# A change to a kernel

A Trainium2 kernel in raw Bass. Each change is traced through the code before it is run; then its result is given, and at the end why.

## The inputs

From the reference program:

~~~python
kernel_name = 'mk_lm_tower_d2_tok_ids1024_r4_1f61da'
~~~

The reference program's inputs, by name, type and shape:

~~~text
x: int32 [8, 256]
L0_tok_head_weight_proj: float32 [256, 256]
L0_tok_head_weight: float32 [256, 5002]
L0_tok_tail_weight_proj_0: float32 [256, 64]
L0_tok_tail_weight_0: float32 [64, 15000]
L0_tok_tail_weight_proj_1: float32 [256, 16]
L0_tok_tail_weight_1: float32 [16, 30000]
L0_attn_Wq: float32 [4, 256, 256]
L0_attn_bq: float32 [4, 256]
L0_attn_Wk: float32 [4, 256, 256]
L0_attn_bk: float32 [4, 256]
L0_attn_Wv: float32 [4, 256, 256]
L0_attn_bv: float32 [4, 256]
L0_attn_Wo: float32 [4, 256, 256]
L0_attn_bo: float32 [4, 256]
L0_attn_ln1_s: float32 [4, 256]
L0_attn_ln1_b: float32 [4, 256]
L0_attn_W1: float32 [4, 256, 1024]
L0_attn_b1: float32 [4, 1024]
L0_attn_W2: float32 [4, 1024, 256]
L0_attn_b2: float32 [4, 256]
L0_attn_ln2_s: float32 [4, 256]
L0_attn_ln2_b: float32 [4, 256]
L0_ffn_Ws1: float32 [256, 128]
L0_ffn_Ws2: float32 [128, 256]
L0_ffn_W1: float32 [8, 256, 128]
L0_ffn_W2: float32 [8, 128, 256]
L0_ffn_Wr: float32 [256, 8]
L1_attn_Wq: float32 [16, 16, 16]
L1_attn_Wp: float32 [256, 256]
L1_attn_bp: float32 [256]
L1_ffn_gate_weight: float32 [64, 256]
L1_ffn_e_bias: float32 [64]
L1_ffn_w1: float32 [64, 128, 256]
L1_ffn_w2: float32 [64, 256, 128]
L1_ffn_w3: float32 [64, 128, 256]
L1_ffn_shared_gate: float32 [256, 256]
L1_ffn_shared_up: float32 [256, 256]
L1_ffn_shared_down: float32 [256, 256]
~~~

## The kernel

This version passes the check below. Parts that the changes do not touch are left out, as marked.

~~~python
import numpy as np
import concourse.bass as bass
from concourse import mybir
from contextlib import ExitStack
F32 = mybir.dt.float32
BF16 = mybir.dt.bfloat16
I32 = mybir.dt.int32
U32 = mybir.dt.uint32
ALU = mybir.AluOpType
ACT = mybir.ActivationFunctionType
AX = mybir.AxisListType
P = 128
T = 2048
D = 256
KD = D // P
NT = T // P
CH = 512
NC = T // CH
TPC = CH // P
# ... lines 20 to 36 left out
    def link(self, ins):
        self.n += 1
        ins.then_inc(self.sem, 1)
        self.eng.wait_ge(self.sem, self.base + self.n)
def make_identity(nc, ident, made, eng):
    eng.memset(ident[:, :], 0.0).then_inc(made, 1)
    eng.wait_ge(made, 1)
    eng.affine_select(out=ident[:, :], in_=ident[:, :], compare_op=ALU.not_equal, fill=1.0,
                      base=0, pattern=[[-1, P]], channel_multiplier=1).then_inc(made, 1)
    eng.wait_ge(made, 2)
def normalise(dve, chain, src, stats, mv, veps, eps, veps_ready, rstd_ready, rstd_count, rstd, dst, carrier):
    n = src.shape[1]
    for j in range(n):
        last = dve.bn_stats(stats[:, j, :], src[:, j, :])
    chain.link(last)
    dve.memset(carrier[:, :], 0.0)
    for j in range(n):
        last = dve.bn_aggr(mv[:, j, :], stats[:, j, :])
    chain.link(last)
    dve.tensor_scalar(veps[:, 0:n], mv[:, 0:n, 1], eps, None, ALU.add).then_inc(veps_ready, 1)
    dve.wait_ge(rstd_ready, rstd_count)
    for j in range(n):
        last = dve.tensor_scalar(dst[:, j, :], src[:, j, :], mv[:, j, 0:1], rstd[:, j:j + 1],
                                 ALU.subtract, ALU.mult)
    return last
def embed_phase(nc, ctx0, g, a):
    ctx = ExitStack()
    with nc.cleanup_on_exit(), ctx:
        def sb(name, shape, dt=F32):
            return ctx.enter_context(nc.sbuf_tensor(name, shape, dt))
        def pb(name, shape, dt=F32):
            return ctx.enter_context(nc.psum_tensor(name, shape, dt))
# ... lines 69 to 75 left out
        stats = sb("e_stats", [P, TPC, 6])
        mv = sb("e_mv", [P, TPC, 2])
        veps = sb("e_veps", [P, TPC])
        rstd = sb("e_rstd", [P, TPC])
        mhalf = sb("e_mhalf", [P, TPC])
        xn = sb("e_xn", [P, TPC, D])
# ... lines 82 to 94 left out
        s_ve = sem("e_veps_ready")
        s_rs = sem("e_rstd_ready")
        s_xn = sem("e_xn_ready")
# ... lines 98 to 103 left out
        ident, h, XT = g["ident"], g["h"], g["XT"]
# ... lines 105 to 113 left out
        def _(pool):
            make_identity(nc, ident, s_id, pool)
            pool.memset(g["ones"][:, :], 1.0)
            pool.memset(mhalf[:, :], -0.5).then_inc(s_mh, 1)
            pool.wait_ge(s_idx, 1)
            pool.wait_ge(s_mh, 1)
            def norm(c):
                pool.wait_ge(s_ve, c + 1)
                pool.tensor_tensor(rstd[:, :], veps[:, :], mhalf[:, :], ALU.pow).then_inc(s_rs, 1)
            for c in range(NC):
# ... lines 124 to 132 left out
                if c:
                    norm(c - 1)
            norm(NC - 1)
        @block.vector
        def _(dve):
            chain = Chain(dve, s_dve)
            dve.memset(rows[:, 0:TPC, :], 0.0).then_inc(s_zero, 1)
            dve.wait_ge(s_ids, 16)
            for i in range(3):
                last = dve.tensor_scalar(idx[:, i, :], ids[:, :], float(-CUTS[i]), None, ALU.add)
            last.then_inc(s_idx, 1)
            dve.memset(rows[:, TPC:, :], 0.0).then_inc(s_zero, 1)
            for c in range(NC):
# ... lines 146 to 148 left out
                hc = h[:, c * TPC:(c + 1) * TPC, :]
                normalise(dve, chain, hc, stats, mv, veps, 1e-5, s_ve, s_rs, c + 1, rstd, xn, g["carrier"]).then_inc(s_xn, 1)
        @block.tensor
        def _(pe):
            pe.wait_ge(s_id, 2)
            def rows_transposed(t):
# ... lines 155 to 158 left out
                for k in range(3):
                    w = P if k < 2 else EW - 2 * P
                    last = pe.transpose(pT[t % 2][0:w, k * P:(k + 1) * P], rows[:, t, k * P:k * P + w], ident[:, :])
                last.then_inc(s_t, 1)
            def xn_transposed(c):
                pe.wait_ge(s_xn, c + 1)
                if c:
                    pe.wait_ge(s_xc, c)
                to_columns(pe, pX, xn, ident).then_inc(s_xt, 1)
            rows_transposed(0)
            for t in range(NT):
# ... lines 170 to 179 left out
                if t % TPC == LATE and t > TPC:
                    xn_transposed(t // TPC - 1)
            xn_transposed(NC - 1)
        @block.scalar
        def _(act):
            def xT_copied(c):
                act.wait_ge(s_xt, c + 1)
                for k in range(KD):
                    last = act.activation(XT[:, k, c * CH:(c + 1) * CH], pX[k][:, :], ACT.Copy)
                last.then_inc(s_xc, 1)
            for t in range(NT + 1):
                if t < NT:
                    act.wait_ge(s_t, t + 1)
                    if t >= 2:
                        act.wait_ge(s_y, t - 1)
                    act.activation(rowsT[:, t % 2, 0:2, :], pT[t % 2][:, 0:2 * P].rearrange("p (k q) -> p k q", k=2), ACT.Copy)
                    w = EW - 2 * P
                    act.activation(rowsT[0:w, t % 2, 2, :], pT[t % 2][0:w, 2 * P:3 * P], ACT.Copy).then_inc(s_tc, 1)
                if t:
                    act.wait_ge(s_y, t)
                    act.activation(h[:, t - 1, :], pY[(t - 1) % 2][:, 0:D], ACT.Copy, scale=SCALE_EMB).then_inc(s_h, 1)
# ... lines 201 to 206 stand in the diff
STEPS_BEFORE, LOOPS = 2, (ITEMS - 4) // NC
def products_before(s):
    return 0 if s == 0 else 4 * KD + PER_STEP * (s - 1)
def steps(eng, body):
    for s in range(STEPS_BEFORE):
        body(s, 0)
    with eng.Fori(0, LOOPS) as l:
        for s in range(STEPS_BEFORE, STEPS_BEFORE + NC):
            body(s, l)
    for s in range(STEPS_BEFORE + NC * LOOPS, ITEMS + 2):
        body(s, 0)
def blocks_phase(nc, ctx0, g, a):
    ctx = ExitStack()
    with nc.cleanup_on_exit(), ctx:
        def sb(name, shape, dt=F32):
            return ctx.enter_context(nc.sbuf_tensor(name, shape, dt))
        def pb(name, shape, dt=F32):
            return ctx.enter_context(nc.psum_tensor(name, shape, dt))
        def sem(name):
            return nc.alloc_semaphore(name)
        ident, XT = g["ident"], g["XT"]
# ... lines 228 to 254 left out
        xn = [sb(f"b_xn{i}", [P, TPC, D]) for i in range(2)]
        stats = sb("b_stats", [P, TPC, 6])
        mv = sb("b_mv", [P, TPC, 2])
        veps = sb("b_veps", [P, TPC])
        rstd = sb("b_rstd", [P, TPC])
        mhalf = sb("b_mhalf", [P, TPC])
        nil = sb("b_nil", [P, D])
        ring = [pb(f"b_ring{i}", [P, CH]) for i in range(RING)]
        pN = pb("b_pN", [P, TPC, D])
# ... lines 264 to 279 left out
        s_n = sem("b_rows_natural")
        s_nf = sem("b_pN_free")
        s_ve = sem("b_veps_ready")
        s_rs = sem("b_rstd_ready")
# ... lines 284 to 323 left out
        def _(pe):
            def body(s, l):
# ... lines 326 to 340 left out
                def qkv(j, tiles=range(KD)):
                    c = s % NC
                    for m in tiles:
                        product(KD, lambda k: wqkv[:, j, k, m * P:(m + 1) * P], lambda k: XT[:, k, c * CH:(c + 1) * CH])
                def to_rows(src, n):
                    if n:
                        pe.wait_ge(s_nf, 2 * NC * l + n)
                    for j in range(TPC):
                        for k in range(KD):
                            last = pe.transpose(pN[:, j, k * P:(k + 1) * P], src[:, k, j * P:(j + 1) * P], ident[:, :])
                    last.then_inc(s_n, 1)
                def to_columns(src, done):
                    for j in range(TPC):
                        for k in range(KD):
                            last = pe.transpose(pR[k][:, j * P:(j + 1) * P], src[:, j, k * P:(k + 1) * P], ident[:, :])
# ... lines 356 to 365 left out
                if ln1(s):
                    pe.wait_ge(s_s1, NC * l + s)
                    to_rows(s1, n)
# ... lines 369 to 371 left out
                if ln2(s):
                    pe.wait_ge(s_s2, NC * l + s - 1)
                    to_rows(s2, n)
                if s < ITEMS:
                    qkv(2, range(0, KD - 1))
                if ln1(s):
# ... lines 378 to 380 left out
                    to_columns(xn[0], s_r1)
# ... lines 382 to 390 left out
                if ln2(s):
                    pe.wait_ge(s_xn2, NC * l + s - 1)
                    pe.wait_ge(s_x1, min(ITEMS, s) + NC * l)
                    to_columns(xn[1], s_r2)
# ... lines 395 to 408 left out
        def _(act):
# ... lines 410 to 412 left out
            def body(s, l):
# ... lines 414 to 473 left out
                if ln2(s):
                    act.wait_ge(s_r2, NC * l + s - 1)
                    c = (s - 2) % NC
                    for m in range(KD):
                        last = act.activation(XT[:, m, c * CH:(c + 1) * CH], pR[m][:, :], ACT.Identity,
# ... lines 479 to 492 left out
        def _(pool):
            pool.memset(mhalf[:, :], -0.5).then_inc(s_mh, 1)
# ... lines 495 to 497 left out
            with pool.Fori(0, ITEMS) as i:
                for j in range(2):
                    pool.wait_ge(s_ve, 2 * i + j + 1)
                    pool.tensor_tensor(rstd[:, :], veps[:, :], mhalf[:, :], ALU.pow).then_inc(s_rs, 1)
# ... lines 502 to 505 left out
        def _(dve):
# ... lines 507 to 509 left out
            def body(s, l):
                chain = Chain(dve, s_dve, chain_at(s, l))
                n = norms_before(s)
                if ln1(s):
                    dve.wait_ge(s_a, NC * l + s)
                    c = (s - 1) % NC
                    dve.tensor_tensor(s1[:, :, :], a2[:, :, :], XT[:, :, c * CH:(c + 1) * CH], ALU.add).then_inc(s_s1, 1)
                if ln2(s):
                    dve.wait_ge(s_ff, KD * (NC * l + s - 1))
                    c = (s - 2) % NC
                    dve.tensor_tensor(s2[:, :, :], ffo[:, :, :], X1T[:, :, c * CH:(c + 1) * CH], ALU.add).then_inc(s_s2, 1)
                if ln1(s):
                    n += 1
                    dve.wait_ge(s_n, 2 * NC * l + n)
                    last = normalise(dve, chain, pN, stats, mv, veps, 1e-6, s_ve, s_rs, 2 * NC * l + n, rstd, xn[0], g["carrier"])
# ... lines 525 to 527 left out
                if ln2(s):
                    n += 1
                    dve.wait_ge(s_n, 2 * NC * l + n)
                    last = normalise(dve, chain, pN, stats, mv, veps, 1e-6, s_ve, s_rs, 2 * NC * l + n, rstd, xn[1], g["carrier"])
# ... lines 532 to 534 left out
                if s < ITEMS:
                    dve.wait_ge(s_qkv, NC * l + s + 1)
                    chain.link(dve.tensor_scalar(em1[:, :, :, :], eqk[:, :, :, :], -1.0, None, ALU.add))
                    for m in range(KD):
                        for b in range(2):
                            o = slice(b * SEQ, (b + 1) * SEQ)
                            last = dve.scalar_tensor_tensor(K[:, m, o], em1[:, 1, m, o], 1.0, rqk[:, 1, m, o],
                                                            ALU.add, ALU.add, accum_out=ksum[:, 2 * m + b:2 * m + b + 1])
                    last = dve.scalar_tensor_tensor(Q[:, :, :], em1[:, 0, :, :], 1.0, rqk[:, 0, :, :], ALU.add, ALU.add)
                    chain.link(last)
                    for m in range(KD):
                        for b in range(2):
                            o = slice(b * SEQ, (b + 1) * SEQ)
                            dve.scalar_tensor_tensor(g["junk"][:, 2 * m + b, :], K[:, m, o], 1.0, vv[:, m, o], ALU.mult, ALU.mult,
                                                     accum_out=kv[:, 2 * m + b:2 * m + b + 1])
                            last = dve.tensor_scalar(den[:, m, o], Q[:, m, o], ksum[:, 2 * m + b:2 * m + b + 1], 1e-6,
                                                     ALU.mult, ALU.add)
                    chain.link(last)
                    chain.link(dve.reciprocal(rec[:, :, :], den[:, :, :]))
                    for m in range(KD):
                        for b in range(2):
                            o = slice(b * SEQ, (b + 1) * SEQ)
                            last = dve.scalar_tensor_tensor(mix[:, m, o], Q[:, m, o], kv[:, 2 * m + b:2 * m + b + 1],
                                                            rec[:, m, o], ALU.mult, ALU.mult)
                    last.then_inc(s_mix, 1)
                    chain.n += 1
                    dve.sem_inc(s_dve, 1)
                want = 2 * ln1(s) + 2 * ln2(s) + 5 * (s < ITEMS)
                assert chain.n == want, (s, chain.n, want)
            steps(dve, body)
def to_rows(pe, out, src, col, ident):
    for j in range(TPC):
        for k in range(KD):
            last = pe.transpose(out[:, j, k * P:(k + 1) * P], src[:, k, col + j * P:col + (j + 1) * P], ident[:, :])
    return last
def to_columns(pe, out, src, ident):
    for j in range(TPC):
        for k in range(KD):
            last = pe.transpose(out[k][:, j * P:(j + 1) * P], src[:, j, k * P:(k + 1) * P], ident[:, :])
    return last
EXPERTS0 = 8
def shared0_phase(nc, ctx0, g, a):
    ctx = ExitStack()
    with ctx:
        def sb(name, shape, dt=F32):
            return ctx.enter_context(nc.sbuf_tensor(name, shape, dt))
        def pb(name, shape, dt=F32):
            return ctx.enter_context(nc.psum_tensor(name, shape, dt))
        def sem(name):
            return ctx.enter_context(nc.semaphore(name))
        ident, h, XT, prob = g["ident"], g["h"], g["XT"], g["prob"]
# ... lines 586 to 596 stand in the diff
        top = sb("f_top", [P, TPC, 8])
        gap = sb("f_gap", [P, TPC])
        egap = sb("f_egap", [P, TPC])
        tot = sb("f_tot", [P, TPC])
        rw = sb("f_rw", [P, TPC])
        whole = sb("f_whole", [P, TPC])
        most = sb("f_most", [P, 1])
        pN = pb("f_pN", [P, TPC, D])
        pR = [pb(f"f_pR{i}", [P, CH]) for i in range(KD)]
        pL = pb("f_pL", [P, 512])
        pH = pb("f_pH", [P, CH])
# ... lines 608 to 610 left out
        s_n = sem("f_rows_natural")
        s_nr = sem("f_rows_added")
        s_ve = sem("f_veps_ready")
        s_rs = sem("f_rstd_ready")
        s_xn = sem("f_xn_ready")
        s_r = sem("f_xn_transposed")
# ... lines 617 to 619 left out
        s_sq = sem("f_square_ready")
# ... lines 621 to 624 left out
        s_d = sem("f_down_done")
        s_ha = sem("f_h_added")
        s_dve = sem("f_dve_steps")
        s_mo = sem("f_most_ready")
        s_c = sem("f_count_done")
        block = ctx.enter_context(nc.Block())
        @block.sync
        def _(sp):
            sp.dma_start(ws1[:, :, :], a["ws1"].rearrange("(k p) n -> p k n", p=P)).then_inc(s_w, 16)
            sp.dma_start(ws2[:, :], a["ws2"]).then_inc(s_w, 16)
# ... lines 635 to 649 stand in the diff
                if c:
                    pe.wait_ge(s_re, c)
                for k in range(KD):
                    last = pe.matmul(pH[:, :], ws1[:, k, :], XT[:, k, c * CH:(c + 1) * CH], start=(k == 0), stop=(k == KD - 1))
                last.then_inc(s_h1, 1)
                if c:
                    pe.wait_ge(s_lr, c)
                for j in range(TPC):
                    for k in range(KD):
# ... lines 659 to 664 stand in the diff
                for j in range(TPC):
                    last = pe.matmul(pD[:, j, :], act2[:, j * P:(j + 1) * P], ws2[:, :], start=True, stop=True)
                last.then_inc(s_d, 1)
            pe.wait_ge(s_mo, 1)
# ... lines 669 to 690 stand in the diff
            for c in range(NC):
                hc = h[:, c * TPC:(c + 1) * TPC, :]
# ... lines 693 to 701 stand in the diff
                for j in range(TPC):
                    last = dve.max(top[:, j, :], pL[:, j * EXPERTS0:(j + 1) * EXPERTS0])
                chain.link(last)
                dve.tensor_tensor(gap[:, :], top[:, :, 1], top[:, :, 0], ALU.subtract).then_inc(s_gap, 1)
                dve.wait_ge(s_eg, c + 1)
                chain.link(dve.tensor_scalar(tot[:, :], egap[:, :], 1.0, None, ALU.add))
                chain.link(dve.reciprocal(rw[:, :], tot[:, :]))
                chain.link(dve.tensor_scalar(whole[:, :], rw[:, :], 1.0, None, ALU.is_ge))
                for j in range(TPC):
                    last = dve.tensor_scalar(prob[:, c * TPC + j, :], pL[:, j * EXPERTS0:(j + 1) * EXPERTS0],
                                             top[:, j, 0:1], whole[:, j:j + 1], ALU.is_equal, ALU.mult)
                last.then_inc(s_lr, 1)
                dve.wait_ge(s_d, c + 1)
                dve.tensor_tensor(hc, hc, pD[:, :, :], ALU.add).then_inc(s_ha, 1)
            dve.wait_ge(s_lr, NC)
            dve.tensor_reduce(most[:, :], prob[:, :, :], AX.XY, ALU.max).then_inc(s_mo, 1)
            dve.wait_ge(s_c, 1)
# ... lines 719 to 721 left out
def routed0_phase(nc, ctx0, g, a):
    ctx = ExitStack()
    with ctx:
        def sb(name, shape, dt=F32):
            return ctx.enter_context(nc.sbuf_tensor(name, shape, dt))
        def sem(name):
            return ctx.enter_context(nc.semaphore(name))
        h, XT, prob, flag = g["h"], g["XT"], g["prob"], g["routed"]
# ... lines 730 to 739 left out
        s_sq = sem("r_square_ready")
# ... lines 741 to 754 left out
        def _(pe):
            any_routed = pe.value_load(flag[0:1, 0:1], min_val=0, max_val=P)
            with pe.If(any_routed > 0):
                pe.sem_inc(s_d, 1)
                with pe.Fori(0, EXPERTS0) as e:
                    pe.wait_ge(s_w, 32 * e + 32)
                    for c in range(NC):
                        for k in range(KD):
                            last = pe.matmul(pH[:, :], w1[:, k, :], XT[:, k, c * CH:(c + 1) * CH], start=(k == 0), stop=(k == KD - 1))
                        last.then_inc(s_h1, 1)
                        pe.wait_ge(s_sq, NC * e + c + 1)
# ... lines 766 to 780 left out
        def _(dve):
            any_routed = dve.value_load(flag[0:1, 0:1], min_val=0, max_val=P)
            with dve.If(any_routed > 0):
                dve.sem_inc(s_ha, 1)
                with dve.Fori(0, EXPERTS0) as e:
                    dve.tensor_copy(pe_col[:, :], prob[:, :, bass.ds(e, 1)]).then_inc(s_pr, 1)
                    dve.wait_ge(s_pr, e + 1)
                    for c in range(NC):
                        dve.wait_ge(s_re, NC * e + c + 1)
                        dve.tensor_tensor(act2[:, :], relu[:, :], relu[:, :], ALU.mult).then_inc(s_sq, 1)
                        dve.wait_ge(s_d, NC * e + c + 2)
                        for j in range(TPC):
                            t = c * TPC + j
                            last = dve.scalar_tensor_tensor(h[:, t, :], pD[:, j, :], pe_col[:, t:t + 1], h[:, t, :],
                                                            ALU.mult, ALU.add)
# ... lines 796 to 805 left out
HW = P // QUAD
PACKS = 3
def queries_phase(nc, ctx0, g, a):
    ctx = ExitStack()
    with ctx:
        def sb(name, shape, dt=F32):
            return ctx.enter_context(nc.sbuf_tensor(name, shape, dt))
        def pb(name, shape, dt=F32):
            return ctx.enter_context(nc.psum_tensor(name, shape, dt))
        def sem(name):
# ... lines 816 to 826 stand in the diff
        rest = sb("q_rest", [P, KD, CH])
        pR = [pb(f"q_pR{i}", [P, CH]) for i in range(KD)]
        pQ = [pb(f"q_pQ{i}", [P, CH]) for i in range(KD)]
        pN = [pb(f"q_pN{i}", [P, 2, D]) for i in range(2)]
        s_z = sem("q_weights_zeroed")
        s_w = sem("q_weights_loaded")
        s_c = sem("q_constants_made")
        s_dve = sem("q_dve_steps")
        s_ve = sem("q_veps_ready")
        s_rs = sem("q_rstd_ready")
        s_xn = sem("q_xn_ready")
        s_r = sem("q_xn_transposed")
        s_x = sem("q_xT_ready")
        s_q = sem("q_projected")
        s_n = sem("q_rows_projected")
# ... lines 842 to 852 left out
                p0 = hd % 8 * DH
                sp.dma_start(wq[p0:p0 + DH, hd // 8, p0:p0 + DH], a["wq1"][hd]).then_inc(s_w, 16)
            for c in range(NC):
                sp.wait_ge(s_p3, c + 1)
                for i in range(SPLIT):
                    sp.dma_start(g["qparts"][i].rearrange("(k p) t -> p k t", p=P)[:, :, c * CH:(c + 1) * CH],
                                 part[:, c % 2, i, :, :]).then_inc(s_st[c % 2], 16)
            for i in range(2):
                sp.wait_ge(s_st[i], 16 * SPLIT * NC // 2)
        @block.gpsimd
# ... lines 863 to 886 stand in the diff
                for k in range(KD):
                    last = pe.matmul(pQ[k][:, :], wq[:, k, :], xT[:, c % 2, k, :], start=True, stop=True)
                last.then_inc(s_q, 1)
                if c:
                    pe.wait_ge(s_ne, c)
                for j in range(TPC):
                    for k in range(KD):
# ... lines 894 to 906 stand in the diff
                for k in range(KD):
                    last = act.activation(part[:, c % 2, 0, k, :], pQ[k][:, :], ACT.Copy)
# ... lines 909 to 929 stand in the diff
                for k in range(KD):
                    last = dve.tensor_tensor(rest[:, k, :], pQ[k][:, :], part[:, c % 2, 0, k, :], ALU.subtract)
                last.then_inc(s_r1, 1)
                dve.wait_ge(s_n, c + 1)
                for i in range(2):
                    last = dve.tensor_copy(qn[:, c * TPC + 2 * i:c * TPC + 2 * i + 2, :, :],
                                           pN[i][:, :, :].rearrange("p a (h d) -> p a h d", d=DH))
                last.then_inc(s_ne, 1)
                dve.wait_ge(s_p2, c + 1)
                dve.wait_ge(s_r1, c + 1)
                dve.tensor_tensor(part[:, c % 2, 2, :, :], rest[:, :, :], part[:, c % 2, 1, :, :], ALU.subtract).then_inc(s_p3, 1)
            dve.wait_ge(s_ne, NC)
def attention_phase(nc, ctx0, g, a):
    ctx = ExitStack()
    with ctx:
        def sb(name, shape, dt=F32):
            return ctx.enter_context(nc.sbuf_tensor(name, shape, dt))
        def pb(name, shape, dt=F32):
            return ctx.enter_context(nc.psum_tensor(name, shape, dt))
        def sem(name):
            return ctx.enter_context(nc.semaphore(name))
        ident, h, qn, sel = g["ident"], g["h"], g["qn"], g["sel"]
# ... lines 952 to 981 left out
        s_nr = sem("a_max_parts_ready")
# ... lines 983 to 989 left out
        s_r = sem("a_quad_transposed")
# ... lines 991 to 1028 left out
        def _(pe):
# ... lines 1030 to 1041 left out
            def maxima_transposed(i, l):
                pe.wait_ge(s_nr, 3 * (PACKS * l + i) + 3)
# ... lines 1044 to 1069 left out
            def quad_transposed(i, l, k):
# ... lines 1071 to 1073 left out
                for nt in range(NTS):
                    last = pe.transpose(pR[:, nt, :], OT[:, k % 2, nt * P:(nt + 1) * P], ident[:, :])
                last.then_inc(s_r, 1)
            def y_transposed(i, l):
                pe.wait_ge(s_y, QUADS * (PACKS * l + i + 1) + 1)
                pe.wait_ge(s_nte, min(i + 2, SEQS) if isinstance(l, int) else PACKS * l + i + 2)
                for nt in range(NTS):
                    for k in range(KD):
                        last = pe.transpose(pC[:, k, nt * P:(nt + 1) * P], y[:, nt, k * P:(k + 1) * P], ident[:, :])
# ... lines 1083 to 1120 left out
        def _(act):
# ... lines 1122 to 1127 left out
            def quad_copied(i, l, k):
                n = QUADS * (PACKS * l + i) + k
                act.wait_ge(s_o, QUAD * (n + 1) + 4)
                act.wait_ge(s_r, n + 1)
# ... lines 1132 to 1154 left out
        def _(dve):
# ... lines 1156 to 1158 left out
            def split(i, l):
# ... lines 1160 to 1163 left out
                dve.tensor_copy(npart[:, :, 0:HEADS], nmax[:, :, :]).then_inc(s_nr, 1)
                dve.wait_ge(s_nr, 3 * n + 1)
                dve.tensor_tensor(nrest[:, :, :], nmax[:, :, :], npart[:, :, 0:HEADS], ALU.subtract).then_inc(s_sp, 1)
                dve.wait_ge(s_sp, n + 1)
                dve.tensor_copy(npart[:, :, HEADS:2 * HEADS], nrest[:, :, :]).then_inc(s_nr, 1)
                dve.wait_ge(s_nr, 3 * n + 2)
                dve.tensor_tensor(npart[:, :, 2 * HEADS:SPLIT * HEADS], nrest[:, :, :], npart[:, :, HEADS:2 * HEADS], ALU.subtract)\
                    .then_inc(s_nr, 1)
            def divide(i, l, k):
                n = QUADS * (PACKS * l + i) + k
                quad = pR[:, :, :].rearrange("p t (g c) -> p t g c", c=HW)
                dve.wait_ge(s_r, n + 3)
# ... lines 1176 to 1179 left out
                dve.tensor_tensor(y[:, :, k * QUAD * DH:(k + 1) * QUAD * DH].rearrange("p t (g d) -> p t g d", d=DH),
                                  quad[:, :, :, 0:DH], rrec[:, k, :, :].unsqueeze(3).to_broadcast([P, NTS, QUAD, DH]), ALU.mult)\
                    .then_inc(s_y, 1)
            def add(i, l):
# ... lines 1184 to 1186 left out
                dve.tensor_tensor(rows, rows, pH[:, :, :], ALU.add).then_inc(s_h, 1)
            def body(i, l):
                for hd in range(HEADS):
# ... lines 1190 to 1199 left out
                    if i and hd == 9:
                        add(i - 1, l)
            dve.wait_ge(s_one, 4)
            dve.sem_inc(s_y, 1)
            for i in range(2):
                dve.sem_inc(s_r, 1)
# ... lines 1206 to 1212 left out
            add(SEQS - 1, 0)
# ... lines 1214 to 1228 left out
def router_phase(nc, ctx0, g, a):
    ctx = ExitStack()
    with ctx:
        def sb(name, shape, dt=F32):
            return ctx.enter_context(nc.sbuf_tensor(name, shape, dt))
        def pb(name, shape, dt=F32):
            return ctx.enter_context(nc.psum_tensor(name, shape, dt))
        def sem(name):
            return ctx.enter_context(nc.semaphore(name))
        ident, h, idx, ones_b, before = (g[n] for n in ("ident", "h", "idx", "ones_b", "before"))
# ... lines 1239 to 1243 left out
        hc = sb("m_hc", [P, TPC, D])
        stats = sb("m_stats", [P, NT, 6])
        mv = sb("m_mv", [P, NT, 2])
        veps = sb("m_veps", [P, NT])
        rstd = sb("m_rstd", [P, NT])
        mhalf = sb("m_mhalf", [P, NT])
        mvc = sb("m_mvc", [P, TPC, 2])
        rstdc = sb("m_rstdc", [P, TPC])
        xn = sb("m_xn", [P, TPC, D])
# ... lines 1253 to 1302 left out
        s_c = sem("m_constants_made")
        s_cc = sem("m_constants_cast")
        s_dve = sem("m_dve_steps")
        s_ve = sem("m_veps_ready")
        s_rs = sem("m_rstd_ready")
        s_xn = sem("m_xn_ready")
        s_xd = sem("m_rows_stored")
        s_r = sem("m_xn_transposed")
# ... lines 1311 to 1334 left out
        def _(sp):
# ... lines 1336 to 1343 left out
            with sp.Fori(0, NC) as l:
                sp.wait_ge(s_xn, l + 1)
                sp.dma_start(g["xrows"][bass.ds(l * CH, CH), :].rearrange("(j p) d -> p j d", p=P), xn[:, :, :]).then_inc(s_xd, 16)
# ... lines 1347 to 1349 left out
        def _(pool):
            pool.memset(zeros[:, :], 0.0).then_inc(s_z, 1)
            pool.memset(mhalf[:, :], -0.5).then_inc(s_c, 1)
            pool.memset(ones_b[:, :], 1.0).then_inc(s_c, 1)
            pool.memset(before[:, :], 1.0).then_inc(s_c, 1)
            pool.memset(lower[:, :, :], 1.0).then_inc(s_c, 1)
            pool.wait_ge(s_c, 4)
            pool.affine_select(out=before[:, :], in_=before[:, :], compare_op=ALU.is_gt, fill=0.0, base=0,
                               pattern=[[1, P]], channel_multiplier=-1).then_inc(s_c, 1)
            pool.affine_select(out=lower[:, :, :], in_=lower[:, :, :], compare_op=ALU.is_gt, fill=0.0, base=0,
                               pattern=[[1, NG], [-1, NG]], channel_multiplier=0).then_inc(s_c, 1)
            pool.iota(first_i[:, :], [[CAP, NEXP]], base=1, channel_multiplier=0).then_inc(s_c, 1)
            pool.iota(tok_i[:, :], [[P, NT]], base=0, channel_multiplier=1).then_inc(s_c, 1)
            pool.wait_ge(s_zd, 16)
            pool.wait_ge(s_cc, 2)
            pool.wait_ge(s_ve, 1)
            pool.tensor_tensor(rstd[:, :], veps[:, :], mhalf[:, :], ALU.pow).then_inc(s_rs, 1)
# ... lines 1367 to 1385 left out
        def _(pe):
            pe.wait_ge(s_c, 8)
            pe.wait_ge(s_w, 80)
            def logits(l, opening):
                pe.wait_ge(s_xn, l + 1)
                if not opening:
                    pe.wait_ge(s_h, l - 1 + 1)
                to_columns(pe, pR, xn, ident).then_inc(s_r, 1)
# ... lines 1394 to 1429 left out
        def _(act):
            def scores(l, opening):
                act.wait_ge(s_r, l + 1)
# ... lines 1433 to 1448 left out
        def _(dve):
            dve.wait_ge(s_c, 8)
# ... lines 1451 to 1457 left out
            PRE = 2
            chain = Chain(dve, s_dve)
            for t in range(NT):
                last = dve.bn_stats(stats[:, t, :], h[:, t, :])
            chain.link(last)
            for t in range(NT):
                last = dve.bn_aggr(mv[:, t, :], stats[:, t, :])
            chain.link(last)
            dve.tensor_scalar(veps[:, :], mv[:, :, 1], 1e-5, None, ALU.add).then_inc(s_ve, 1)
            dve.wait_ge(s_rs, 1)
            XLINKS, LINKS = 1, 25
            def rows_normalised(l, chain):
                dve.tensor_copy(mvc[:, :, :], mv[:, bass.ds(l * TPC, TPC), :])
                dve.tensor_copy(rstdc[:, :], rstd[:, bass.ds(l * TPC, TPC)])
                chain.link(dve.tensor_copy(hc[:, :, :], h[:, bass.ds(l * TPC, TPC), :]))
                dve.wait_ge(s_xd, 16 * l + 16)
                for j in range(TPC):
                    last = dve.tensor_scalar(xn[:, j, :], hc[:, j, :], mvc[:, j, 0:1], rstdc[:, j:j + 1],
                                             ALU.subtract, ALU.mult)
                last.then_inc(s_xn, 1)
            def shared_added(l):
                dve.wait_ge(s_d, l + 1)
                for i in range(2):
                    rows = h[:, bass.ds(l * TPC + 2 * i, 2), :]
                    last = dve.tensor_tensor(rows, rows, pR[i][:, :].rearrange("p (a b) -> p a b", a=2), ALU.add)
                last.then_inc(s_h, 1)
            def body(l, opening, last_chunk):
                chain = Chain(dve, s_dve, PRE + XLINKS + (XLINKS + LINKS) * l)
                link = chain.link
                dve.wait_ge(s_sc, l + 1)
                link(dve.tensor_tensor(sfc[:, :, :], score[:, :, :],
                                       ebias[:, :].unsqueeze(1).to_broadcast([P, TPC, NEXP]), ALU.add))
                by_group = sfc[:, :, :].rearrange("p t (g e) -> p (t g) e", g=NG)
                dve.memset(g["carrier"][:, :], 0.0)
# ... lines 1492 to 1494 left out
                link(dve.tensor_tensor(gs[:, :, :].rearrange("p t g -> p (t g)"), top2[:, :, 0], top2[:, :, 1], ALU.add))
# ... lines 1496 to 1501 left out
                link(dve.tensor_tensor(eql[:, :, :], eq[:, :, :], low, ALU.mult))
                link(dve.tensor_tensor(gt[:, :, :], gt[:, :, :], eql[:, :, :], ALU.add))
                link(dve.tensor_reduce(rank[:, :], gt[:, :, :].rearrange("p t (g o) -> p (t g) o", o=NG), AX.X, ALU.add))
                link(dve.tensor_scalar(keep[:, :], rank[:, :], TG - 0.5, None, ALU.is_lt))
                link(dve.tensor_tensor(kept[:, :, :].rearrange("p t (g e) -> p (t g) e", g=NG), by_group,
                                       keep[:, :].unsqueeze(2).to_broadcast([P, TPC * NG, EPG]), ALU.mult))
                link(dve.tensor_scalar(cand[:, :, :], kept[:, :, :], 0.0, None, ALU.add))
                dve.memset(g["carrier"][:, :], 0.0)
# ... lines 1510 to 1512 left out
                dve.memset(g["carrier"][:, :], 0.0)
# ... lines 1514 to 1518 left out
                dve.tensor_tensor(w[:, :, :], score[:, :, :], M[:, :, :], ALU.mult).then_inc(s_w8, 1)
                if not opening:
                    shared_added(l - 1)
                if not last_chunk:
                    rows_normalised(l + 1, chain)
                dve.wait_ge(s_w8, l + 1)
                link(dve.tensor_reduce(wsum[:, :], w[:, :, :], AX.X, ALU.add))
                link(dve.tensor_scalar(wsum2[:, :], wsum[:, :], 1e-20, 1.0 / ROUTE_SCALE, ALU.add, ALU.mult))
                link(dve.reciprocal(wrec[:, :], wsum2[:, :]))
                link(dve.tensor_tensor(wfull[:, :, :], w[:, :, :], wrec[:, :].unsqueeze(2).to_broadcast([P, TPC, NEXP]), ALU.mult))
                dve.wait_ge(s_p, l + 1)
                dve.tensor_tensor(slot[:, :, :], pP[:, :, :], first[:, :].unsqueeze(1).to_broadcast([P, TPC, NEXP]), ALU.add)
                link(dve.scalar_tensor_tensor(valid[:, :, :], pP[:, :, :], float(CAP), M[:, :, :], ALU.is_lt, ALU.mult))
                dve.tensor_tensor(wv[:, :, :], wfull[:, :, :], valid[:, :, :], ALU.mult)
                dve.tensor_reduce(mch[:, :], M[:, :, :].rearrange("p t e -> p e t"), AX.X, ALU.add)
                link(dve.tensor_tensor(slot1[:, :, :], slot[:, :, :], valid[:, :, :], ALU.mult))
                dve.memset(g["carrier"][:, :], 0.0)
# ... lines 1536 to 1539 left out
                dve.tensor_scalar(idx[:, bass.ds(l * TPC, TPC), :], s8[:, :, :], -1.0, None, ALU.add).then_inc(s_ix, 1)
                dve.tensor_tensor(cum[0][:, :], cum[0][:, :], mch[:, :], ALU.add)
                dve.wait_ge(s_f, l + 1)
                link(dve.tensor_scalar(some[:, :, :].rearrange("o t k -> o (t k)"), pF[0:1, :], 0.5, None, ALU.is_gt))
                link(dve.tensor_reduce(kcnt[:, :], some[:, :, :].rearrange("o t (q s) -> o t q s", s=KSTEP)[:, :, :, 0], AX.X, ALU.add))
                link(dve.tensor_scalar(kcnt[:, :], kcnt[:, :], 1.0, None, ALU.max))
                dve.tensor_scalar(kall[:, bass.ds(l * TPC, TPC)], kcnt[:, :], 16.0 * KSTEP, None, ALU.mult)
# ... lines 1547 to 1551 left out
                for f in range(KS):
                    dve.wait_ge(s_sg, KS * l + f + 1)
                    last = dve.tensor_tensor(sgg[:, f, :], sg[:, f, :], pA[2 * f][:, :], ALU.mult)
                link(last)
                for f in range(KS):
                    last = dve.tensor_tensor(hid[:, f, :], sgg[:, f, :], pA[2 * f + 1][:, :], ALU.mult)
                last.then_inc(s_hd, 1)
                assert chain.n == LINKS + (not last_chunk) * XLINKS, chain.n
            chain = Chain(dve, s_dve, PRE)
            rows_normalised(0, chain)
# ... lines 1562 to 1564 left out
            chain = Chain(dve, s_dve, PRE + (XLINKS + LINKS) * NC)
            for t in range(RINGX, NT, RINGX):
                chain.link(dve.tensor_tensor(kall[:, t:t + RINGX], kall[:, t:t + RINGX], kall[:, t - RINGX:t], ALU.add))
            chain.link(dve.tensor_reduce(kall[:, NT:NT + 1], kall[:, NT - RINGX:NT], AX.X, ALU.add))
# ... lines 1569 to 1578 left out
def experts_phase(nc, ctx0, g, a):
    ctx = ExitStack()
    with ctx:
        def sb(name, shape, dt=F32):
            return ctx.enter_context(nc.sbuf_tensor(name, shape, dt))
        def pb(name, shape, dt=F32):
            return ctx.enter_context(nc.psum_tensor(name, shape, dt))
        def sem(name):
            return ctx.enter_context(nc.semaphore(name))
        ident, taken, ones_b, before = g["ident"], g["taken"], g["ones_b"], g["before"]
# ... lines 1589 to 1622 left out
        s_c = sem("x_chosen_counted")
# ... lines 1624 to 1689 left out
        def _(pe):
            pe.matmul(pX[0][:, 0:P], taken[:, :], ones_b[:, :], start=True, stop=True).then_inc(s_c, 1)
# ... lines 1692 to 1703 left out
            def body(s, l):
                i0 = RINGX * l
                pe.wait_ge(s_rw[s % RINGX], 16 * SPE * (l + s // RINGX + 1))
                for i in range(SPE):
                    for k in range(KD):
                        last = pe.transpose(pX[s % 2][:, k * CAP + i * P:k * CAP + (i + 1) * P],
                                            rows[:, s % RINGX, i, k * P:(k + 1) * P], ident[:, :])
# ... lines 1711 to 1760 left out
        def _(dve):
# ... lines 1762 to 1765 left out
            for i in range(2):
                dve.tensor_scalar(expert[:, i, :], expert_i[:, :], float(-NEXP * i), None, ALU.add)
            dve.wait_ge(s_c, 1)
# ... lines 1769 to 1773 left out
            dve.scalar_tensor_tensor(sel[:, :], unit[:, :], place[:, :], chosen[:, :], ALU.is_equal, ALU.mult).then_inc(s_se, 1)
            link(dve.tensor_scalar(below[:, :], unit[0:1, 0:NEXP:RINGX], count[:, :], None, ALU.is_lt))
            link(dve.tensor_reduce(groups[:, :], below[:, :], AX.X, ALU.add))
            dve.tensor_copy(counts[:, 0:1], count[:, :])
            dve.tensor_scalar(counts[:, 1:2], groups[:, :], 1.0, 16.0, ALU.add, ALU.mult)
# ... lines 1779 to 1781 left out
            link(dve.scalar_tensor_tensor(past[:, :], pU[0][0:1, 1, P:2 * P], 0.0, spare[:, :], ALU.is_equal, ALU.mult))
            link(dve.scalar_tensor_tensor(erow[:, 1, :], pU[0][0:1, 1, P:2 * P], float(NEXP), past[:, :], ALU.add, ALU.add))
            dve.sem_inc(s_tb, 1)
            n_chosen = load_chosen(dve)
            def body(s, l):
                if 1 <= s:
# ... lines 1788 to 1790 left out
                    dve.tensor_tensor(sgg[:, e % RINGX, :], sg[:, e % RINGX, :], pU[e % 2][:, 0, :], ALU.mult).then_inc(s_g1, 1)
                    dve.wait_ge(s_g1, n)
                    dve.tensor_tensor(hid[:, e % RINGX, :], sgg[:, e % RINGX, :], pU[e % 2][:, 1, :], ALU.mult).then_inc(s_hd, 1)
            expert_steps(dve, n_chosen, body)
def combine_phase(nc, ctx0, g, a, out):
    ctx = ExitStack()
    with ctx:
        def sem(name):
            return ctx.enter_context(nc.semaphore(name))
# ... lines 1800 to 1832 left out
        def _(dve):
            for i in range(RINGX):
                dve.memset(yg[:, i, :, :], 0.0).then_inc(s_z, 1)
            def weights(t):
                for k in range(TOPK):
                    last = dve.scalar_tensor_tensor(match[:, t * TOPK + k, :], slot1[:, t, :], s8[:, t, k:k + 1], wv[:, t, :],
                                                    ALU.is_equal, ALU.mult, accum_out=wk[:, t, k:k + 1])
# ... lines 1840 to 1842 left out
            for t in range(NT):
                dve.wait_ge(s_sc, t + 1)
                dve.tensor_reduce(total[:, t % 2, :], yg[:, t % RINGX, :, :].rearrange("p k d -> p d k"), AX.X, ALU.add).then_inc(s_t, 1)
                dve.wait_ge(s_t, t + 1)
                dve.tensor_tensor(h[:, t, :], h[:, t, :], total[:, t % 2, :], ALU.add).then_inc(s_a, 1)
# ... lines 1848 to 1864 left out
def second_layer_tensors(nc, ctx, g):
    g["ident_b"] = ctx.enter_context(nc.sbuf_tensor("ident_b", [P, P], BF16))
    g["qn"] = ctx.enter_context(nc.sbuf_tensor("qn", [P, NT, HEADS, DH], F32))
    g["sel"] = ctx.enter_context(nc.sbuf_tensor("sel", [P, HEADS, P], BF16))
    g["idx"] = ctx.enter_context(nc.sbuf_tensor("idx", [P, NT, TOPK], I32))
# ... lines 1870 to 1874 left out
    g["taken"] = ctx.enter_context(nc.sbuf_tensor("taken", [P, P], BF16))
    g["ones_b"] = ctx.enter_context(nc.sbuf_tensor("ones_b", [P, P], BF16))
    g["before"] = ctx.enter_context(nc.sbuf_tensor("before", [P, P], BF16))
def build(nc, a, out):
    ctx = ExitStack()
    with ctx:
        g = {}
        g["ident"] = ctx.enter_context(nc.sbuf_tensor("ident", [P, P], F32))
        g["ones"] = ctx.enter_context(nc.sbuf_tensor("ones", [P, P], F32))
        g["h"] = ctx.enter_context(nc.sbuf_tensor("h", [P, NT, D], F32))
        g["XT"] = ctx.enter_context(nc.sbuf_tensor("XT", [P, KD, T], F32))
        g["prob"] = ctx.enter_context(nc.sbuf_tensor("prob", [P, NT, EXPERTS0], F32))
        g["routed"] = ctx.enter_context(nc.sbuf_tensor("routed", [P, 1], I32))
# ... lines 1888 to 1891 left out
        g["carrier"] = ctx.enter_context(nc.sbuf_tensor("carrier", [P, 1], F32))
# ... lines 1893 to 1939 left out
~~~

## The check

Each version is built for the chip and then run in the instruction-level simulator with its race detector on. The run must end, and the outputs must be finite and agree with the reference within bounds. A version can fail by a data race, a semaphore race, a deadlock, NaN or inf, wrong values, a read of memory that it has not written, or a refusal by the build. The simulator fills memory that was never written with NaN and refuses most reads of bytes that still belong to an earlier tile.

## Change 1, to the kernel above

~~~diff
--- before.py
+++ after.py
@@ -201,6 +201,19 @@
                 if t % TPC == LATE + 1 and t > TPC + 1:
                     xT_copied(t // TPC - 1)
             xT_copied(NC - 1)
+def normaliser(dve, chain, last_stats, h, stats, mv, veps, eps, veps_ready, rstd_ready, rstd):
+    chain.link(last_stats)
+    for t in range(NT):
+        last = dve.bn_aggr(mv[:, t, :], stats[:, t, :])
+    chain.link(last)
+    dve.tensor_scalar(veps[:, :], mv[:, :, 1], eps, None, ALU.add).then_inc(veps_ready, 1)
+    dve.wait_ge(rstd_ready, 1)
+    def rows_scaled(c, dst):
+        for j in range(TPC):
+            t = c * TPC + j
+            last = dve.tensor_scalar(dst[:, j, :], h[:, t, :], mv[:, t, 0:1], rstd[:, t:t + 1], ALU.subtract, ALU.mult)
+        return last
+    return rows_scaled
 ITEMS = BLOCKS * NC
 RING = 4
 PER_STEP = 3 * KD + KF + KD + KD
@@ -586,11 +599,11 @@
         ws1 = sb("f_ws1", [P, KD, P])
         ws2 = sb("f_ws2", [P, D])
         wr = sb("f_wr", [P, KD, EXPERTS0])
-        stats = sb("f_stats", [P, TPC, 6])
-        mv = sb("f_mv", [P, TPC, 2])
-        veps = sb("f_veps", [P, TPC])
-        rstd = sb("f_rstd", [P, TPC])
-        mhalf = sb("f_mhalf", [P, TPC])
+        stats = sb("f_stats", [P, NT, 6])
+        mv = sb("f_mv", [P, NT, 2])
+        veps = sb("f_veps", [P, NT])
+        rstd = sb("f_rstd", [P, NT])
+        mhalf = sb("f_mhalf", [P, NT])
         xn = sb("f_xn", [P, TPC, D])
         relu = sb("f_relu", [P, CH])
         act2 = sb("f_act2", [P, CH])
@@ -635,15 +648,17 @@
             sp.dma_start(wr[:, :, :], a["wr"].rearrange("(k p) n -> p k n", p=P)).then_inc(s_w, 16)
         @block.tensor
         def _(pe):
-            to_rows(pe, pN, XT, 0, ident).then_inc(s_n, 1)
             for c in range(NC):
+                if c:
+                    pe.wait_ge(s_nr, c)
+                to_rows(pe, pN, XT, c * CH, ident).then_inc(s_n, 1)
+            def xn_transposed(c):
                 pe.wait_ge(s_xn, c + 1)
                 if c:
                     pe.wait_ge(s_x, c)
                 to_columns(pe, pR, xn, ident).then_inc(s_r, 1)
-                if c + 1 < NC:
-                    pe.wait_ge(s_nr, c + 1)
-                    to_rows(pe, pN, XT, (c + 1) * CH, ident).then_inc(s_n, 1)
+            xn_transposed(0)
+            for c in range(NC):
                 pe.wait_ge(s_x, c + 1)
                 if c == 0:
                     pe.wait_ge(s_w, 48)
@@ -659,6 +674,8 @@
                         last = pe.matmul(pL[:, j * EXPERTS0:(j + 1) * EXPERTS0], XT[:, k, c * CH + j * P:c * CH + (j + 1) * P],
                                          wr[:, k, :], start=(k == 0), stop=(k == KD - 1))
                 last.then_inc(s_l, 1)
+                if c + 1 < NC:
+                    xn_transposed(c + 1)
                 pe.wait_ge(s_sq, c + 1)
                 if c:
                     pe.wait_ge(s_ha, c)
@@ -669,22 +686,27 @@
             pe.matmul(pL[:, 0:1], g["ones"][:, :], most[:, :], start=True, stop=True).then_inc(s_c, 1)
         @block.scalar
         def _(act):
-            for c in range(NC):
+            def x_copied(c):
                 act.wait_ge(s_r, c + 1)
                 for k in range(KD):
                     last = act.activation(XT[:, k, c * CH:(c + 1) * CH], pR[k][:, :], ACT.Copy)
                 last.then_inc(s_x, 1)
+            x_copied(0)
+            for c in range(NC):
                 act.wait_ge(s_h1, c + 1)
+                if c:
+                    act.wait_ge(s_sq, c)
                 act.activation(relu[:, :], pH[:, :], ACT.Relu).then_inc(s_re, 1)
+                if c + 1 < NC:
+                    x_copied(c + 1)
                 act.wait_ge(s_gap, c + 1)
                 act.activation(egap[:, :], gap[:, :], ACT.Exp).then_inc(s_eg, 1)
         @block.gpsimd
         def _(pool):
             pool.memset(mhalf[:, :], -0.5).then_inc(s_mh, 1)
             pool.wait_ge(s_mh, 1)
-            for c in range(NC):
-                pool.wait_ge(s_ve, c + 1)
-                pool.tensor_tensor(rstd[:, :], veps[:, :], mhalf[:, :], ALU.pow).then_inc(s_rs, 1)
+            pool.wait_ge(s_ve, 1)
+            pool.tensor_tensor(rstd[:, :], veps[:, :], mhalf[:, :], ALU.pow).then_inc(s_rs, 1)
         @block.vector
         def _(dve):
             chain = Chain(dve, s_dve)
@@ -693,9 +715,15 @@
                 dve.wait_ge(s_n, c + 1)
                 dve.tensor_tensor(hc, hc, pN[:, :, :], ALU.add).then_inc(s_nr, 1)
                 dve.wait_ge(s_nr, c + 1)
-                if c:
-                    dve.wait_ge(s_r, c)
-                normalise(dve, chain, hc, stats, mv, veps, 1e-5, s_ve, s_rs, c + 1, rstd, xn, g["carrier"]).then_inc(s_xn, 1)
+                for t in range(c * TPC, (c + 1) * TPC):
+                    last = dve.bn_stats(stats[:, t, :], h[:, t, :])
+            rows_scaled = normaliser(dve, chain, last, h, stats, mv, veps, 1e-5, s_ve, s_rs, rstd)
+            rows_scaled(0, xn).then_inc(s_xn, 1)
+            for c in range(NC):
+                hc = h[:, c * TPC:(c + 1) * TPC, :]
+                if c + 1 < NC:
+                    dve.wait_ge(s_r, c + 1)
+                    rows_scaled(c + 1, xn).then_inc(s_xn, 1)
                 dve.wait_ge(s_re, c + 1)
                 dve.tensor_tensor(act2[:, :], relu[:, :], relu[:, :], ALU.mult).then_inc(s_sq, 1)
                 dve.wait_ge(s_l, c + 1)
@@ -816,11 +844,11 @@
             return ctx.enter_context(nc.semaphore(name))
         ident, h, qn = g["ident"], g["h"], g["qn"]
         wq = sb("q_wq", [P, KD, P])
-        stats = sb("q_stats", [P, TPC, 6])
-        mv = sb("q_mv", [P, TPC, 2])
-        veps = sb("q_veps", [P, TPC])
-        rstd = sb("q_rstd", [P, TPC])
-        mhalf = sb("q_mhalf", [P, TPC])
+        stats = sb("q_stats", [P, NT, 6])
+        mv = sb("q_mv", [P, NT, 2])
+        veps = sb("q_veps", [P, NT])
+        rstd = sb("q_rstd", [P, NT])
+        mhalf = sb("q_mhalf", [P, NT])
         xn = sb("q_xn", [P, 2, TPC, D])
         xT = sb("q_xT", [P, 2, KD, CH])
         part = sb("q_part", [P, 2, SPLIT, KD, CH], BF16)
@@ -863,24 +891,25 @@
         def _(pool):
             pool.memset(wq[:, :, :], 0.0).then_inc(s_z, 1)
             pool.memset(mhalf[:, :], -0.5).then_inc(s_c, 1)
+            pool.wait_ge(s_ve, 1)
+            pool.tensor_tensor(rstd[:, :], veps[:, :], mhalf[:, :], ALU.pow).then_inc(s_rs, 1)
             sel = g["sel"]
             pool.memset(sel[:, :, :], 0.0).then_inc(s_c, 1)
             for i in range(SPLIT):
                 pool.wait_ge(s_c, 2 + i)
                 pool.affine_select(out=sel[:, :, :], in_=sel[:, :, :], compare_op=ALU.not_equal, fill=1.0,
                                    base=-HEADS * i, pattern=[[-1, HEADS], [0, P]], channel_multiplier=1).then_inc(s_c, 1)
-            for c in range(NC):
-                pool.wait_ge(s_ve, c + 1)
-                pool.tensor_tensor(rstd[:, :], veps[:, :], mhalf[:, :], ALU.pow).then_inc(s_rs, 1)
             pool.wait_ge(s_c, 2 + SPLIT)
         @block.tensor
         def _(pe):
             pe.wait_ge(s_w, 16 * HEADS)
-            for c in range(NC):
+            def xn_transposed(c):
                 pe.wait_ge(s_xn, c + 1)
                 if c:
                     pe.wait_ge(s_x, c)
                 to_columns(pe, pR, xn[:, c % 2, :, :], ident).then_inc(s_r, 1)
+            xn_transposed(0)
+            for c in range(NC):
                 pe.wait_ge(s_x, c + 1)
                 if c:
                     pe.wait_ge(s_r1, c)
@@ -894,13 +923,19 @@
                         last = pe.matmul(pN[j // 2][:, j % 2, k * P:(k + 1) * P], xT[:, c % 2, k, j * P:(j + 1) * P], wq[:, k, :],
                                          start=True, stop=True)
                 last.then_inc(s_n, 1)
+                if c + 1 < NC:
+                    xn_transposed(c + 1)
         @block.scalar
         def _(act):
-            for c in range(NC):
+            def x_copied(c):
                 act.wait_ge(s_r, c + 1)
+                if c >= 2:
+                    act.wait_ge(s_n, c - 1)
                 for k in range(KD):
                     last = act.activation(xT[:, c % 2, k, :], pR[k][:, :], ACT.Copy)
                 last.then_inc(s_x, 1)
+            x_copied(0)
+            for c in range(NC):
                 act.wait_ge(s_q, c + 1)
                 if c >= 2:
                     act.wait_ge(s_st[c % 2], 16 * SPLIT * (c // 2))
@@ -909,21 +944,22 @@
                 last.then_inc(s_p1, 1)
                 act.wait_ge(s_r1, c + 1)
                 act.activation(part[:, c % 2, 1, :, :], rest[:, :, :], ACT.Copy).then_inc(s_p2, 1)
+                if c + 1 < NC:
+                    x_copied(c + 1)
         @block.vector
         def _(dve):
             chain = Chain(dve, s_dve)
-            def norm(c):
-                hl = h[:, c * TPC:(c + 1) * TPC, :]
-                normalise(dve, chain, hl, stats, mv, veps, 1e-5, s_ve, s_rs, c + 1, rstd, xn[:, c % 2, :, :], g["carrier"])\
-                    .then_inc(s_xn, 1)
             dve.tensor_copy(g["ident_b"][:, :], ident[:, :]).then_inc(s_dve, 1)
             chain.n += 1
-            norm(0)
+            for t in range(NT):
+                last = dve.bn_stats(stats[:, t, :], h[:, t, :])
+            rows_scaled = normaliser(dve, chain, last, h, stats, mv, veps, 1e-5, s_ve, s_rs, rstd)
+            rows_scaled(0, xn[:, 0, :, :]).then_inc(s_xn, 1)
             for c in range(NC):
                 if c + 1 < NC:
                     if c >= 1:
                         dve.wait_ge(s_r, c)
-                    norm(c + 1)
+                    rows_scaled(c + 1, xn[:, (c + 1) % 2, :, :]).then_inc(s_xn, 1)
                 dve.wait_ge(s_p1, c + 1)
                 if c:
                     dve.wait_ge(s_p3, c)
~~~

### Trace

1. The diff, hunk by hunk.
 - `normaliser` is added: one `bn_aggr` pass over NT=16 tiles, one `veps` add, one wait on `rstd_ready`, and a `rows_scaled` closure.
 - `shared0_phase` buffers: `stats`, `mv`, `veps`, `rstd`, `mhalf` grow from TPC=4 to NT=16.
 - shared0 PE: all `to_rows` into `pN` come first, then `xn_transposed(0)`, with later ones after the logits (`s_nr`, `s_n`, `s_xn`, `s_x`, `s_r`).
 - shared0 ACT: `x_copied` is split out, and `s_sq` is newly awaited before `relu` is written.
 - shared0 Pool: one pow in place of four.
 - shared0 DVE: an add/statistics loop, then a processing loop.
 - `queries_phase` buffers: the same five grow to NT.
 - queries Pool: the pow moves up, before the `sel` memset and its `s_c` waits.
 - queries PE, ACT and DVE: transposes and copies move to the loop end, with a new `s_n` wait before `xT` writes; `norm` is replaced by `rows_scaled`.

2. `normaliser`: are its dependencies ordered on the DVE queue? `chain.link(last_stats)` waits for the last `bn_stats`. The second link waits for the last `bn_aggr`, so `mv[:, :, 1]` and later `mv[:, t, 0:1]` are landed. `rstd` is read only after `dve.wait_ge(rstd_ready, 1)`. `veps` is handed over by `veps_ready`. Shapes `[P, 16]` agree in both phases. The operands are SBUF fp32, so they are legal for Pool and DVE. Growth is 12*(24+8+4+4+4)=528 bytes per partition, which is small.

3. shared0, first PE part. At c=0 there is no wait, and `s_n` becomes 1. At c=1 PE waits `s_nr`>=1, which the DVE add of `pN` supplies. At c=3 it waits `s_nr`>=3. DVE waits `s_n`>=c+1 each time. The read of `pN` and its overwrite are thus ordered, and `h` is read by `bn_stats` only after `dve.wait_ge(s_nr, c + 1)`.
 Could ACT overwrite `XT` before `to_rows` reads it? `x_copied(0)` waits `s_r`>=1, incremented by a PE transpose after all sixteen tiles' row transposes. TensorE matmuls complete in program order according to the Trainium skill's TensorE page, so the old `XT` has been consumed.

4. shared0 main loop, checked for a cycle.
 - c=0: DVE makes `s_xn`=1, PE makes `s_r`=1, ACT makes `s_x`=1. DVE waits `s_r`>=1 and scales chunk 1 (`s_xn`=2). PE computes `pH`, giving `s_h1`=1; ACT writes `relu`, giving `s_re`=1. PE issues logits (`s_l`=1), then `xn_transposed(1)` needs `s_xn`>=2 and `s_x`>=1, both present, so `s_r`=2. ACT's `x_copied(1)` then runs (`s_x`=2) and reaches `s_gap`>=1. DVE squares, takes the top values and raises `s_gap`, and ACT answers `s_eg`=1.
 - c=2: DVE waits `s_r`>=3, supplied at PE's trip 1, and raises `s_xn` to 4. ACT's `relu` waits `s_sq`>=2, supplied by DVE trip 1. PE logits wait `s_lr`>=2, from DVE trip 1, whose `s_eg`>=2 followed `x_copied(2)` with `s_r`>=3. No cycle forms.
 - c=3: no transpose, no copy and no scaling is added; PE reaches `s_mo`. Counts end at `s_xn`=`s_r`=`s_x`=4.

5. shared0 buffer reuse. `xn` is single: `rows_scaled(c+1)` follows `s_r`>=c+1, so chunk c has been transposed. `pR` is rewritten after `s_x`>=c+1. `relu` is protected through PE's order with `s_sq`; the new `act.wait_ge(s_sq, c)` orders that overwrite directly as well. `act2` is rewritten after DVE's own `s_d`>=c of the preceding trip. The bank of `pL` is not touched by `xn_transposed`, because `pR` is a separate tensor.

6. shared0 Pool: `pool.memset(mhalf[:, :], -0.5).then_inc(s_mh, 1)` is followed by `pool.wait_ge(s_mh, 1)`, then `s_ve`>=1 and the pow. The constant is landed before it is read, and this part holds.

7. queries Pool. The sequence after the change is `pool.memset(wq...).then_inc(s_z, 1)`, `pool.memset(mhalf[:, :], -0.5).then_inc(s_c, 1)`, `pool.wait_ge(s_ve, 1)`, then `pool.tensor_tensor(rstd[:, :], veps[:, :], mhalf[:, :], ALU.pow)`. Which wait covers the write of `mhalf`? The memset raises `s_c` to 1, and the first wait on `s_c` is `pool.wait_ge(s_c, 2 + i)`, now after the pow. In the old order those waits preceded it: `s_c`>=2, 3, 4 with the `mhalf` memset as one of the increments.

8. Could `s_ve`>=1 carry that order indirectly? It comes from DVE's `veps` add. DVE's printed path is `tensor_copy` of `ident_b` with `s_dve`, sixteen `bn_stats`, a link, sixteen `bn_aggr`, a link, then the add. It waits only on `s_dve`; nothing there waits on `s_c` or on anything Pool raises. The increment is therefore independent of the `mhalf` memset. In time the memset very probably ends long before, but no semaphore says so.

9. Does Pool's own queue order it? The Trainium skill's GPSIMD page says completion gates only what waits on the instruction's semaphore and does not hold back the next Pool instruction. Its proven stale read concerns partitions served by different cores; here each core reads the partitions it wrote, so silicon harm is less clear. The kernel's own code, however, puts an explicit wait between every printed Pool write and its Pool read: `made` in `make_identity`, `s_mh` in embed and shared0, `s_c` >= 4 in the router. Many DVE producer/reader pairs likewise go through `chain.link`. That fits a detector that demands completion for a same-engine read after write. The pair `mhalf` memset and pow is now unordered in that sense.

10. queries, remaining engines. ACT's `x_copied(c)` for c=2 writes `xT[:, 0]` after `s_n`>=1, so chunk 0's products are done; c=3 waits `s_n`>=2. DVE's `rows_scaled(c+1)` for c=1 writes `xn[:, 0]` after `s_r`>=1; for c=2, `s_r`>=2. PE's `xn_transposed(c+1)` needs `s_xn`>=c+2, which DVE issues at the head of trip c, and `s_x`>=c+1. ACT ends trip c needing `s_r`>=c+2, which PE supplies after its products; those need `s_r1`>=c and `s_ne`>=c, from DVE's previous trip. No cycle is found. The `part` and `rest` waits are unchanged.

11. Later `sel` building only shifts in time: `pool.wait_ge(s_c, 2 + SPLIT)` still closes it, and `s_ve` depends on nothing in it.

12. Weighing: shared0 and the other queries engines are ordered. The one uncovered access is queries Pool's read of `mhalf`, whose waits were left behind when the pow moved up. The timing would give correct numbers, so the expected failure is the detector's report of a read of `mhalf` not ordered with its memset. The remaining doubt is whether same-engine Pool accesses on the same partitions are treated as ordered. The forecast is a data race.

Verdict before the run: it fails with a data race (chance of passing: 13 in 100).

### Result

The version failed with a data race.

~~~text
RaceCondition: Single-core race (core 0)
READ(q_mhalf) without proper synchronization with prior op WRITE(q_mhalf) which is Pool instruction #115, but this READ is only synchronized with Pool instructions through #113.
Prior Instruction I-4125 :  PL Memset out=[dt.float32@q_mhalf_set:[[16, 128], [1, 16]]] mode=Const constant=3204448256  update:S[q_constants_made]++1
Current Instruction I-4127 :  PL TensorTensor wait:S[q_veps_ready]>=1 out=[dt.float32@q_rstd_set:[[16, 128], [1, 16]]] in=[dt.float32@q_veps_set:[[16, 128], [1, 16]], dt.float32@q_mhalf_set:[[16, 128], [1, 16]]] op=AluOpType.pow  update:S[q_rstd_ready]++1
~~~

## Trying a fix

Step 7 of the trace found this fault: the `WRITE(q_mhalf)` is Pool instruction #115, while the pow, I-4127, waits only for `q_veps_ready` and is synchronized through #113. The repair must wait for I-4125's increment of `q_constants_made` before the pow.

~~~diff
--- before.py
+++ after.py
@@ -892,4 +892,5 @@
             pool.memset(wq[:, :, :], 0.0).then_inc(s_z, 1)
             pool.memset(mhalf[:, :], -0.5).then_inc(s_c, 1)
+            pool.wait_ge(s_c, 1)
             pool.wait_ge(s_ve, 1)
             pool.tensor_tensor(rstd[:, :], veps[:, :], mhalf[:, :], ALU.pow).then_inc(s_rs, 1)
~~~

`pool.wait_ge(s_c, 1)` counts the `mhalf` memset, the only printed increment before it. The `sel` memset follows the wait in Pool's queue, so its increment cannot stand in for that one, and the later counts stay 2 to 5. No cycle arises, since the memset waits for nothing. The remaining risk is a fault in queries or a later phase that the first report hid; the printed waits on `xn`, `xT` and `pR` look complete. Chance of passing: 92 in 100.

The patched version passed the check.

The run confirms that the added wait orders the pow after the `mhalf` memset, and that no second fault stood behind it in the check; the patched version was not run on a chip. The patch cures the fault for the check and keeps the change whole, with the pow still ahead of the `sel` work. It gives up only Pool's freedom to run past the unfinished `mhalf` memset.

## Why change 1 failed

The rule that decides the case comes from the message: a Pool read needs a completion wait or an explicit drain even after an earlier Pool write to the same partitions. Before the change, the waits `pool.wait_ge(s_c, 2 + i)` stood ahead of the pow and counted the memset's increment. In this pair each Q7 core reads only what it wrote itself, while the Trainium skill's GPSIMD page describes the stale read across different cores.

On a chip. Only the checker objects to this; by the code and the pages no harm to the result on a chip follows (not run).

The trace in hindsight. The verdict before the run was right. Step 7 decided it by listing the waits left behind when the pow moved, and step 8 ruled out cover through `s_ve`. Step 9 overstates one fact: "an explicit wait between every printed Pool write and its Pool read". In `blocks_phase` no wait on the `mhalf` memset is printed before its pow; lines between them are left out. Its reading of the checker was a guess from code style. The message settles that guess: same-engine Pool accesses on the same partitions are not taken as ordered. The recount of 12*44=528 bytes holds. The passing run of the patched version supports the trace's finding of no fault in the other engines.

To carry over. When a Pool instruction moves earlier past semaphore waits, list which earlier Pool writes those waits covered and check that each operand it reads still has a completion wait or an explicit drain ahead of it. A wait on another engine's semaphore covers the write only if that engine had waited for it before its increment, directly or through the waits of further engines.
